# A change to a kernel

A Trainium2 kernel in raw Bass. Each change is traced through the code before it is run; then its result is given, and at the end why.

## The inputs

From the reference program:

~~~python
kernel_name = 'mk_audio_tower_d2_tok_audfeat768_r4_bfa199'
~~~

The reference program's inputs, by name, type and shape:

~~~text
x: float32 [16, 256, 192]
L0_tok_Wqkv: float32 [192, 576]
L0_tok_bqkv: float32 [576]
L0_tok_Wproj: float32 [192, 192]
L0_tok_bproj: float32 [192]
L0_attn_W_qkv: float32 [192, 576]
L0_attn_W_proj: float32 [192, 192]
L0_attn_b_proj: float32 [192]
L0_attn_gamma: float32 [192]
L0_attn_beta: float32 [192]
L0_attn_random_features: float32 [64, 16]
L0_ffn_Wg: float32 [3, 192]
L0_ffn_W1: float32 [3, 192, 768]
L0_ffn_b1: float32 [3, 768]
L0_ffn_W2: float32 [3, 768, 192]
L0_ffn_b2: float32 [3, 192]
L1_attn_A: float32 [192, 16]
L1_attn_W_delta: float32 [192, 192]
L1_attn_delta_bias: float32 [192]
L1_attn_W_B: float32 [3072, 192]
L1_attn_W_C: float32 [3072, 192]
L1_ffn_W1: float32 [128, 192]
L1_ffn_b1: float32 [128]
L1_ffn_W2: float32 [192, 128]
L1_ffn_b2: float32 [192]
L1_ffn_Wo: float32 [192, 192]
L1_ffn_bo: float32 [192]
L1_ffn_gamma: float32 [192]
L1_ffn_beta: float32 [192]
~~~

## The kernel

This version passes the check below. Parts that the changes do not touch are left out, as marked.

~~~python
from contextlib import ExitStack
import concourse.bass as bass
from concourse import mybir
fp32 = mybir.dt.float32
fp16 = mybir.dt.float16
i32 = mybir.dt.int32
ALU = mybir.AluOpType
ACT = mybir.ActivationFunctionType
AX = mybir.AxisListType
NB, NRAW, C = 16, 256, 192
P = 128
CR = C - P
W, NQ = 2, 64
T = W * NQ
H, D = 12, 16
HP = H // 2
VC = 2 * D + 1
M = 64
E, F = 3, 768
FT = F // P
N = 16
I = 128
GB = 4
G = NB // GB
GT = GB * T
# ... lines 26 to 32 left out
A_Q, A_V, A_P = 3 * C, 3 * C + 6 * P, 3 * C + 6 * P + C
STG = 1280
SC = STG // P
NCH = 2 + E + NS // SC
# ... lines 37 to 40 left out
        self.sem, self.per = sem, per
def wait(e, signal, g, k):
    assert 1 <= k <= signal.per, k
    e.wait_ge(signal.sem, g * signal.per + k)
def again(e, signal, g, k, back=1):
# ... lines 46 to 48 left out
def tower(nc, x_t, w_att0, w_att1, w_exp, b_exp, w_scan, tproj_in, tbq_in, tbv_in, rows_in, rf_in, wg_in, w2_in, b2_in,
          a_in, dbias_in, fw1_in, fw2_in, fwo_in, fb_in, out):
    ctx = ExitStack()
    with ctx:
        def sb(name, shape, dt=fp32):
            return ctx.enter_context(nc.sbuf_tensor(name, shape, dt))
        def once(name):
            return ctx.enter_context(nc.semaphore(name))
        def signal(name, per):
            return Signal(ctx.enter_context(nc.semaphore(name)), per)
# ... lines 59 to 63 left out
        pairmask = sb("pairmask", [P, 2, D + 1])
        feat = sb("feat", [P, 4, M])
        featrow = sb("featrow", [P, M])
        tbq_a, tbq_r = sb("tbq_a", [P, 2]), sb("tbq_r", [CR, 2])
        tbv = sb("tbv", [HP * D, 2])
        tproj = sb("tproj", [HP * D, 2, C])
# ... lines 70 to 72 left out
        wg_a, wg_r = sb("wg_a", [P, E]), sb("wg_r", [CR, E])
        w1_h, w1_l = sb("w1_h", [P, E * F], fp16), sb("w1_l", [P, E * F], fp16)
        w1_d = sb("w1_d", [P, E * F], fp16)
        w1_e = sb("w1_e", [P, E * F], fp16)
        b2_row = sb("b2_row", [1, E * C])
        w2 = sb("w2", [P, E * FT * C])
# ... lines 79 to 87 left out
        x_h, x_l = sb("x_h", [P, 2, GT], fp16), sb("x_l", [P, 2, GT], fp16)
        x_d = sb("x_d", [P, 2, GT], fp16)
        x_e = sb("x_e", [P, 2, GT], fp16)
        s_x, s_dt = sb("s_x", [P, 2, GT]), sb("s_dt", [P, 2, GT])
        xn = sb("xn", [P, GB, C + CR])
# ... lines 93 to 97 left out
        t_v = sb("t_v", [P, 2, W * HP, VC])
        p_v = sb("p_v", [P, GB, H, D + 1])
        def carve(arena, layout):
            at, views = 0, []
            for rows_, *dims in layout:
                n = 1
                for d in dims:
                    n *= d
                v = arena[0:rows_, at:at + n]
                if len(dims) == 2:
                    v = v.rearrange("p (a b) -> p a b", b=dims[1])
                elif len(dims) == 3:
                    v = v.rearrange("p (a b c) -> p a b c", b=dims[1], c=dims[2])
                views.append(v)
                at += n
            return views
        t_qa, t_ka = sb("t_qa", [P, W, P]), sb("t_ka", [P, W, P])
        t_qr, t_kr = sb("t_qr", [CR, W, P]), sb("t_kr", [CR, W, P])
        t_qx, t_qxr = t_qa[:, :, 0:NQ], t_qr[:, :, 0:NQ]
        t_qm, t_qmr = sb("t_qm", [P, W, 8, NQ]), sb("t_qmr", [CR, W, 4, NQ])
# ... lines 118 to 127 stand in the diff
        m_l, m_ls, m_e, m_eq = (sb(f"m_{n}", [P, GB, E]) for n in ("l", "ls", "e", "eq"))
        m_mx, m_sum, m_w = sb("m_mx", [P, GB]), sb("m_sum", [P, GB]), sb("m_w", [P, GB])
        m_t = sb("m_t", [P, 2, GB])
        m_idx = sb("m_idx", [P, GB], i32)
        NA_, NW, NH = 3, 3, 3
        scan_arena = sb("scan_arena", [P, (NA_ + NW + NH + 2) * GT])
        s_a, s_w, s_h, s_acc = carve(scan_arena, [(P, NA_, GT), (P, NW, GT), (P, NH, GT), (P, 2, GT)])
        stage, = carve(scan_arena, [(P, 2, 2, STG)])
        rows, fwoT_a, fwoT_r, fw2_a, fw2_r, tbv_b, fb2_a, fb2_r, fb2_ab, fb2_rb, b_stage = carve(arena, [
            (1, ROWS, C), (P, C), (CR, C), (P, I), (CR, I), (HP * D, 2, P), (P, 1), (CR, 1), (P, P), (CR, P), (P, 2, F)])
        k_xa, k_xr, f_h, k_xn = carve(scan_arena, [(P, GT), (CR, GT), (I, GT), (P, GB, C)])
# ... lines 139 to 141 left out
        ps = ctx.enter_context(nc.psum_tensor("ps", [P, 8, 512], fp32))
        def bank(n, rows_=P, a=0, b=512):
            return ps[0:rows_, n, a:b]
# ... lines 145 to 158 left out
                                    signal("t_exp", 3 * GB))
        t_pT, t_pTa, t_pTd = signal("t_pT", 3 * GB), signal("t_pTa", 2 * GB), signal("t_pTd", GB)
        t_ops, t_rden, t_on = signal("t_ops", GB), signal("t_rden", GB), signal("t_on", 2 * GB)
        t_oT, t_oTs, t_y, t_h = signal("t_oT", GB), signal("t_oTs", GB), signal("t_y", GB), signal("t_h", GB)
        gT = signal("gT", 4)
        g_hi, g_lo = signal("g_hi", 8), signal("g_lo", 8)
# ... lines 165 to 172 stand in the diff
                                             signal("m_st", 9), signal("m_ex", 1))
        m_up, m_act, m_dn, m_res = signal("m_up", GB), signal("m_act", 2 * GB), signal("m_dn", GB), signal("m_res", GB)
        s_xc, s_dps, s_zs = signal("s_xc", 2), signal("s_dps", 2), signal("s_zs", 2)
        s_abs, s_exp, s_ln, s_dlt = signal("s_abs", 1), signal("s_exp", 1), signal("s_ln", 1), signal("s_dlt", 1)
        s_as, s_ws, s_wxs, s_a0 = signal("s_as", NT), signal("s_ws", NT), signal("s_wxs", NT), signal("s_a0", NT)
        s_bps, s_cps = signal("s_bps", NT), signal("s_cps", NT)
# ... lines 179 to 183 left out
        f_up, f_rl, f_dn, f_b = signal("f_up", 1), signal("f_rl", 1), signal("f_dn", 2), signal("f_b", 2)
        f_g, f_be, f_out, o_out = signal("f_g", 1), signal("f_be", 1), signal("f_out", 1), signal("o_out", 16)
        CHUNKS = [[(0, j) for j in range(4)], [(1, j) for j in range(4)], [(0, 4), (0, 5), (1, 4), (1, 5)]]
        S_BANK = (1, 2, 1)
        T_BANK = (2, 1, 2)
        ROT = (5, 3, 4)
# ... lines 190 to 197 stand in the diff
            return ((0, 1) if g >= G - 2 and i % 2 else (6, 7))[c]
        def program(attention, middle, scan, setup=None):
# ... lines 200 to 217 stand in the diff
            landed[c % 2] += 16 * (3 if 2 <= c < 2 + E else 1)
            D_STAGE.append(landed[c % 2])
        def chunk_tiles(c):
            if c < 2:
                r = slice(0, A_Q) if c == 0 else slice(A_Q, AW)
                return aw_h[:, r], aw_l[:, r], aw_d[:, r], WS
            if c < 2 + E:
                r = slice(F * (c - 2), F * (c - 1))
                return w1_h[:, r], w1_l[:, r], w1_d[:, r], ES
            r = slice(SC * (c - 2 - E), SC * (c - 1 - E))
# ... lines 228 to 231 left out
        def _(e):
            def load_chunk(c):
                if c >= 2:
                    e.wait_ge(c_hi[c - 2], 2 if c - 2 not in range(2, 2 + E) else 5)
                    e.wait_ge(c_lo[c - 2], 2 if c - 2 not in range(2, 2 + E) else 3)
                if c < 2:
                    src = (w_att0, w_att1)[c]
                elif c < 2 + E:
                    src = w_exp[c - 2, :, :, :]
                else:
                    src = w_scan[c - 2 - E, :, :, :]
                n = src.shape[-1]
                e.dma_start(stage[:, c % 2, :, 0:n], src if c >= 2 else src[:, :, :]).then_inc(d_stage[c % 2], 16)
                if 2 <= c < 2 + E:
# ... lines 246 to 285 left out
            for b, c in enumerate(range(7, NCH)):
# ... lines 287 to 305 left out
        def _(e):
            tt = e.tensor_tensor
# ... lines 308 to 316 left out
            e.affine_select(out=headmask[:, :], in_=headmask[:, :], compare_op=ALU.is_ge, fill=0.0, base=0,
                            pattern=[[-D, 8]], channel_multiplier=1).then_inc(c_mask, 1)
            e.affine_select(out=pairmask[:, :, :], in_=pairmask[:, :, :], compare_op=ALU.is_ge, fill=0.0, base=0,
                            pattern=[[-M, 2], [0, D + 1]], channel_multiplier=1).then_inc(c_mask, 1)
            e.wait_ge(c_mask, 5)
            e.affine_select(out=headmask[:, :], in_=headmask[:, :], compare_op=ALU.is_ge, fill=0.0, base=D - 1,
                            pattern=[[D, 8]], channel_multiplier=-1).then_inc(c_mask, 1)
            e.affine_select(out=pairmask[:, :, :], in_=pairmask[:, :, :], compare_op=ALU.is_ge, fill=0.0, base=M - 1,
                            pattern=[[M, 2], [0, D + 1]], channel_multiplier=-1).then_inc(c_mask, 1)
            e.wait_ge(c_mask, 7)
            tt(halfmask[:, :], headmask[:, 0:4], headmask[:, 4:8], ALU.add).then_inc(c_mask, 1)
            e.memset(minus_half[:, :], -0.5).then_inc(c_mem, 1)
            e.memset(t_v[:, :, :, 2 * D:VC], 1.0).then_inc(c_mem, 1)
            e.memset(p_v[:, :, :, D:D + 1], 1.0).then_inc(c_mem, 1)
            e.wait_ge(c_mem, 6)
            def split_x(g, b):
# ... lines 333 to 340 left out
                tt(tx_l[:, n, :], x_raw[:, 0, :], tx_h[:, n, 0, :], ALU.subtract).then_inc(x_lo.sem, 1)
                tt(tx_e[:, n, :], x_raw[0:CR, 1, :], tx_h[0:CR, n, 1, :], ALU.subtract).then_inc(x_lo.sem, 1)
            def queries(g, b):
# ... lines 344 to 346 left out
                tt(t_qm[:, :, :, :], t_qx[:, :, :].unsqueeze(2).to_broadcast([P, W, 8, NQ]),
                   headmask[:, :].unsqueeze(1).unsqueeze(3).to_broadcast([P, W, 8, NQ]), ALU.mult).then_inc(t_qmask.sem, 1)
                wait(e, t_qmax, g, 2 * b + 2)
                tt(t_qmr[:, :, :, :], t_qxr[:, :, :].unsqueeze(2).to_broadcast([CR, W, 4, NQ]),
                   headmask[0:CR, 0:4].unsqueeze(1).unsqueeze(3).to_broadcast([CR, W, 4, NQ]), ALU.mult).then_inc(t_qmask.sem, 1)
            def rstd(g, k):
                wait(e, ln_aggr, g, GB * (k + 1))
                e.tensor_scalar(ln_ve[:, :], ln_mv[:, :, 1], EPS, None, ALU.add).then_inc(ln_eps.sem, 1)
                wait(e, ln_eps, g, k + 1)
                tt(ln_rs[:, :], ln_ve[:, :], minus_half[:, :], ALU.pow).then_inc(ln_rstd.sem, 1)
            def duplicate(g, k, n):
                wait(e, ln_norm, g, GB * (k + 1))
                e.tensor_copy(xn[:, :, C:C + CR], xn[:, :, P:C]).then_inc(ln_dup.sem, 1)
            def bcast(row):
                return bc[:, row, :].unsqueeze(1).to_broadcast([P, GB, C])
            def attention(g):
                if g == 0:
                    split_x(g, 0)
                split_x(g, 1)
                yield
                yield
                queries(g, 0)
                yield
                for b in range(GB):
                    if b + 2 < GB:
                        split_x(g, b + 2)
                    yield
                    yield
                    yield
                    yield
                    if b + 1 < GB:
                        queries(g, b + 1)
                    yield
                    yield
                    yield
                if g + 1 < G:
                    split_x(g + 1, 0)
                yield
                yield
            def middle(g):
                rstd(g, 0)
                yield
                duplicate(g, 0, 0)
                yield
                for _ in range(7):
                    yield
                wait(e, p_fq, g, HP)
                if g == 0:
                    e.wait_ge(c_bcs, 5)
                tt(p_xb[:, :, :], xn[:, :, 0:C], bcast(R_AB), ALU.add).then_inc(p_xbs.sem, 1)
# ... lines 397 to 403 stand in the diff
                yield
                yield
                yield
                rstd(g, 1)
                yield
                yield
                yield
                rstd(g, 2)
                yield
                duplicate(g, 2, 1)
                yield
                for _ in range(7):
                    yield
                rstd(g, 3)
                yield
                duplicate(g, 3, 2)
                yield
                for _ in range(3):
                    yield
            def add_product(g, k):
# ... lines 424 to 431 left out
                else:
                    tt(s_acc[:, half, :], s_acc[:, half, :], s_h[:, k % NH, :], ALU.add).then_inc(s_sum.sem, 1)
            def weigh(g, i):
# ... lines 435 to 437 left out
                tt(s_w[:, i % NW, :], s_w[:, i % NW, :], s_x[:, i // N1, :], ALU.mult).then_inc(s_wxs.sem, 1)
                e.memset(s_a[:, i % NA_, :].rearrange("p (b t) -> p b t", t=T)[:, :, 0:1], 0.0).then_inc(s_a0.sem, 1)
            def scan_step(g, slot):
# ... lines 441 to 450 left out
                elif tail in (1, 6):
                    k = int(tail == 6)
                    wait(e, kn_aggr, g, GB * (k + 1))
                    e.tensor_scalar(kn_ve[:, :], kn_mv[:, :, 1], EPS, None, ALU.add).then_inc(kn_eps.sem, 1)
                    wait(e, kn_eps, g, k + 1)
                    tt(kn_rs[:, :], kn_ve[:, :], minus_half[:, :], ALU.pow).then_inc(kn_rstd.sem, 1)
                elif tail == 4:
                    wait(e, kn_norm, g, GB)
                    tt(h[:, g % 3, :, :], h[:, g % 3, :, :], bcast(R_FBETA), ALU.add).then_inc(f_be.sem, 1)
            def scan(g):
                for slot in range(S_SEGS):
                    scan_step(g, slot)
                    yield
            program(attention, middle, scan)
        @block.scalar
        def _(e):
            act = e.activation
            def split_chunk(c):
                w_hi, _, w_d, scale = chunk_tiles(c)
# ... lines 470 to 473 left out
                if 2 <= c < 2 + E:
# ... lines 475 to 479 left out
            def evac_qk(g, b, dst_q, dst_k, ps_bank, r, bias, done, made):
# ... lines 481 to 484 left out
                for j, dst in enumerate((dst_q, dst_k)):
                    act(dst[:, :, :].rearrange("p w t -> p (w t)"), bank(ps_bank, r, 256 * j, 256 * j + 256), ACT.Identity,
                        bias=bias[:, j:j + 1], scale=1 / WS).then_inc(done.sem, 1)
            def evac_v(g, b):
# ... lines 489 to 493 left out
                act(t_v[:, b % 2, :, 0:2 * D], bank(0, P, 0, W * C).rearrange("p (n d) -> p n d", d=2 * D), ACT.Copy,
                    scale=1 / WS).then_inc(t_vs.sem, 1)
            def hi_parts(g, n):
                q = g % 2
                wait(e, gT, g, n + 1)
                act(x_h[:, q, :], bank(3), ACT.Copy).then_inc(g_hi.sem, 1)
                act(x_d[:, q, :], bank(4), ACT.Copy).then_inc(g_hi.sem, 1)
            def attention(g):
                def exp_chunk(b, c):
                    wait(e, t_sub, g, 3 * b + c + 1)
                    act(t_p[:, 4 * c:4 * c + 4, :], t_p[:, 4 * c:4 * c + 4, :], ACT.Exp, scale=D ** -0.5).then_inc(t_exp.sem, 1)
                def keep_transposed(b, c):
                    wait(e, t_pT, g, 3 * b + c + 1)
                    act(t_p[:, 4 * c:4 * c + 4, :].rearrange("p a b -> p (a b)"), bank(T_BANK[c]), ACT.Copy).then_inc(t_pTa.sem, 1)
                if g == 0:
                    e.wait_ge(d_tok, 16 * 4)
                    e.wait_ge(c_mem, 6)
                evac_qk(g, 0, t_qa, t_ka, 0, P, tbq_a, t_ea, t_qka)
                yield
                evac_qk(g, 0, t_qr, t_kr, 0, CR, tbq_r, t_er, t_qkr)
                yield
                evac_v(g, 0)
                yield
                for b in range(GB):
                    yield
                    exp_chunk(b, 0)
                    yield
                    exp_chunk(b, 1)
                    yield
                    exp_chunk(b, 2)
                    keep_transposed(b, 0)
                    if b + 1 < GB:
                        evac_qk(g, b + 1, t_qa, t_ka, 0, P, tbq_a, t_ea, t_qka)
                    yield
                    if b + 1 < GB:
                        evac_qk(g, b + 1, t_qr, t_kr, 0, CR, tbq_r, t_er, t_qkr)
                    keep_transposed(b, 1)
                    yield
                    if b + 1 < GB:
                        evac_v(g, b + 1)
                    yield
                    yield
                yield
                yield
            def middle(g):
# ... lines 539 to 542 left out
                for half in range(2):
                    for j in range(3 * half, 3 * half + 3):
                        wait(e, p_qk, g, j + 1)
                        act(p_f[64:P, j, :], ps[64:P, ROT[j % 3], :], ACT.Square, scale=1 / WS).then_inc(p_sq.sem, 1)
                    yield
                for j in range(2):
                    wait(e, p_vps, g, j + 1)
                    act(p_v[:, 2 * j:2 * j + 2, :, 0:D],
                        bank(ROT[j], P, 0, 2 * C).rearrange("p (b n d) -> p b n d", b=2, n=H), ACT.Copy,
                        scale=1 / WS).then_inc(p_vs.sem, 1)
                yield
                for j in range(HP):
                    wait(e, p_fq, g, j + 1)
# ... lines 556 to 569 stand in the diff
                    yield
                hi_parts(g, 2)
                yield
                wait(e, m_st, g, 3)
                act(m_e[:, :, :], m_ls[:, :, :], ACT.Exp).then_inc(m_ex.sem, 1)
                yield
# ... lines 576 to 591 left out
                act(s_u[:, :, :], s_u[:, :, :], ACT.Exp, scale=-1.0).then_inc(s_exp.sem, 1)
# ... lines 593 to 595 left out
            def scan_exp(g, i):
# ... lines 597 to 600 left out
                act(s_a[:, i % NA_, :], s_dt[:, i // N1, :], ACT.Exp, scale=a_all[:, i:i + 1]).then_inc(s_as.sem, 1)
# ... lines 602 to 629 left out
            def scan(g):
                for slot in range(S_SEGS):
                    scan_step(g, slot)
                    yield
            def setup(s):
                for c in SETUP[s]:
                    split_chunk(c)
                    yield
            split_chunk(0)
            program(attention, middle, scan, setup)
        @block.tensor
        def _(e):
            mm, tr = nc.tensor.matmul, nc.tensor.transpose
# ... lines 643 to 648 left out
            mm(bank(5, P, 0, C), one, rows[0:1, R_TPROJ, :], start=True, stop=False)
            for s in range(2):
                mm(bank(5, P, 0, C), tbv_b[:, s, :], tproj[:, s, :], start=False, stop=s == 1)
            mm(bank(5, P, C, 2 * C), one, rows[0:1, R_AB, :], start=True, stop=True)
            for n in (0, 1):
                mm(bank(6, P, C * n, C * n + C), one, rows[0:1, 2 + n, :], start=True, stop=True)
                mm(bank(7, P, C * n, C * n + C), one, rows[0:1, 5 + n, :], start=True, stop=True)
            mm(bank(4, P, 0, C), one, rows[0:1, R_FBO, :], start=True, stop=False)
            mm(bank(4, P, 0, C), fb2_ab[:, :], fwoT_a[:, :], start=False, stop=False)
            mm(bank(4, P, 0, C), fb2_rb[:, :], fwoT_r[:, :], start=False, stop=True)
            mm(bank(4, P, C, 2 * C), fw2_a[:, :], fwoT_a[:, :], start=True, stop=False)
            mm(bank(4, P, C, 2 * C), fw2_r[:, :], fwoT_r[:, :], start=False, stop=True).then_inc(c_bcast, 1)
            def split_mm(o, a, b):
                mm(o, a[0], b[0], start=True, stop=False)
                mm(o, a[0], b[1], start=False, stop=False)
                mm(o, a[1], b[0], start=False, stop=False)
                mm(o, a[2], b[2], start=False, stop=False)
                return mm(o, a[3], b[3], start=False, stop=True)
# ... lines 667 to 687 left out
            def values(g, b):
                wait(e, t_er, g, 2 * b + 2)
                for w in range(W):
                    last = split_mm(bank(0, P, C * w, C * w + C), raw_x(b, P * w, P), weights(2 * C, C))
                last.then_inc(t_vps.sem, 1)
            def out_transposed(g, b):
                wait(e, t_on, g, 2 * b + 2)
                for w in range(W):
                    last = tr(bank(0, HP * D, P * w, P * w + P), t_o[:, HP * w:HP * w + HP, :].rearrange("p a b -> p (a b)"), ident[:, :])
                last.then_inc(t_oT.sem, 1)
            def out_projected(g, b):
                wait(e, t_oTs, g, b + 1)
                for s in range(2):
                    last = mm(bank(0, P, 0, C), t_ot[:, s, :, :], tproj[:, s, :], start=s == 0, stop=s == 1)
                last.then_inc(t_y.sem, 1)
            def scores(g, b, c):
# ... lines 704 to 714 left out
                for k, (w, j) in enumerate(CHUNKS[c]):
                    o = bank(S_BANK[c], P, P * k, P * k + P)
                    if j < 4:
                        last = mm(o, t_qm[:, w, 2 * j:2 * j + 2, :], t_ka[:, w, :], start=True, stop=True)
                    else:
                        last = mm(o, t_qmr[:, w, 2 * j - 8:2 * j - 6, :], t_kr[:, w, :], start=True, stop=True)
                last.then_inc(t_s.sem, 1)
            def weights_transposed(g, b, c):
# ... lines 723 to 727 left out
                for k in range(4):
                    last = tr(bank(T_BANK[c], P, P * k, P * k + P), t_p[:, 4 * c + k, :], ident[:, :])
                last.then_inc(t_pT.sem, 1)
            def weighted_values(g, b):
# ... lines 732 to 734 left out
                for c in range(3):
# ... lines 736 to 739 left out
                    for k, (w, j) in enumerate(CHUNKS[c]):
                        n = w * HP + j
                        last = mm(bank(0, P, VC * n, VC * n + VC), t_p[:, 4 * c + k, :], t_v[:, b % 2, n, :], start=True, stop=True)
                last.then_inc(t_ops.sem, 1)
            def to_channels(src):
                for b in range(GB):
                    tr(bank(3, P, T * b, T * b + T), src[:, b, 0:P], ident[:, :])
                for b in range(GB):
                    last = tr(bank(4, P, T * b, T * b + T), src[:, b, P:C + CR], ident[:, :])
                return last
            def attention(g):
                if g == 0:
                    e.wait_ge(c_lo[0], 2)
                    e.wait_ge(c_hi[0], 2)
                    e.wait_ge(c_bcs, 5)
                queries_keys_a(g, 0)
                yield
                queries_keys_r(g, 0)
                yield
                values(g, 0)
                yield
                for b in range(GB):
                    scores(g, b, 0)
                    scores(g, b, 1)
                    if b:
                        out_transposed(g, b - 1)
                    yield
                    scores(g, b, 2)
                    yield
                    if b:
                        out_projected(g, b - 1)
                    weights_transposed(g, b, 0)
                    yield
                    if b + 1 < GB:
                        queries_keys_a(g, b + 1)
                    weights_transposed(g, b, 1)
                    yield
                    if b + 1 < GB:
                        queries_keys_r(g, b + 1)
                    weights_transposed(g, b, 2)
                    yield
                    if b + 1 < GB:
                        values(g, b + 1)
                    yield
                    weighted_values(g, b)
                    yield
                out_transposed(g, GB - 1)
                yield
                out_projected(g, GB - 1)
                yield
            def middle(g):
# ... lines 791 to 799 left out
                to_channels(xn).then_inc(gT.sem, 1)
# ... lines 801 to 803 left out
                if g == 0:
                    for c in range(1, 2 + E):
# ... lines 806 to 809 left out
                def qk_tile(j):
# ... lines 811 to 813 left out
                    split_mm(bank(ROT[j % 3]), weights(A_Q + P * j, P), group_x(q, 0, GT)).then_inc(p_qk.sem, 1)
# ... lines 815 to 820 left out
                for b in range(GB):
# ... lines 822 to 824 left out
                    last = split_mm(bank(ROT[b // 2], P, C * (b % 2), C * (b % 2) + C), group_x(q, T * b, T), weights(A_V, C))
                    if b % 2:
                        last.then_inc(p_vps.sem, 1)
                yield
                for j in range(HP):
# ... lines 830 to 836 left out
                    mm(bank(ROT[(j + 2) % 3]), feat[:, 2 * (j % 2):2 * (j % 2) + 2, :], p_f[:, j // 2, :], start=True,
                       stop=True).then_inc(p_fq.sem, 1)
                    if j % 2:
                        yield
                def features_k(b):
                    if b:
                        wait(e, p_ek, g, b)
                    else:
                        wait(e, p_eq, g, HP)
                    for j in range(3):
                        last = mm(bank(3 + j // 2, P, 256 * (j % 2), 256 * (j % 2) + 256), p_f[:, 3 + j, T * b:T * b + T],
                                  feat[:, :, :], start=True, stop=True)
                    last.then_inc(p_fk.sem, 1)
                features_k(0)
                yield
# ... lines 852 to 872 stand in the diff
                yield
                wait(e, g_hi, g, 4)
                wait(e, g_lo, g, 4)
                for b in range(GB):
                    last = split_mm(bank(ROT[b // 2], P, C * (b % 2), C * (b % 2) + C), group_x(q, T * b, T), weights(A_P, C))
                    if b % 2:
                        last.then_inc(p_pr.sem, 1)
                for _ in range(6):
                    yield
                wait(e, ln_dup, g, 2)
                to_channels(xn).then_inc(gT.sem, 1)
                yield
                wait(e, m_prod, g, 2)
                wait(e, g_hi, g, 6)
                wait(e, g_lo, g, 6)
                mm(bank(5, P, 0, GB * E), ones[:, :], m_pa[:, :, :], start=True, stop=False)
                mm(bank(5, P, 0, GB * E), ones[0:CR, :], m_pr[:, :, :], start=False, stop=True).then_inc(m_log.sem, 1)
                yield
# ... lines 891 to 898 stand in the diff
                        at = bass.ds(chosen[b] * F + P * f, P)
                        last = split_mm(bank(3 + f // 4, P, P * (f % 4), P * (f % 4) + P),
                                        (w1_h[:, at], w1_l[:, at], w1_d[:, at], w1_e[:, at]), group_x(q, T * b, T, P))
                    last.then_inc(m_up.sem, 1)
                def down(b):
                    wait(e, m_act, g, 2 * (b + 1))
# ... lines 905 to 907 left out
                    for f in range(FT):
                        mm(o, m_h[:, b % 2, P * f:P * f + P], w2[:, bass.ds(chosen[b] * (FT * C) + C * f, C)],
                           start=f == 0, stop=False)
                    mm(o, one, b2_row[0:1, bass.ds(chosen[b] * C, C)], start=False, stop=True).then_inc(m_dn.sem, 1)
# ... lines 912 to 922 left out
                to_channels(xn).then_inc(gT.sem, 1)
# ... lines 924 to 934 left out
            def scan_product(o, n, q):
                return split_mm(o, (sw_h[:, n, :], sw_l[:, n, :], sw_d[:, n, :], sw_d[0:CR, n, :]), group_x(q, 0, GT))
            def scan_b(g, i):
# ... lines 938 to 943 left out
                elif i == 0:
                    again(e, f_b, g, 2)
                    again(e, f_rl, g, 1)
                    if g == 0:
                        e.wait_ge(c_bcs, 5)
                        for c in range(2 + E, NCH):
# ... lines 950 to 960 left out
            def scan_step(g, slot):
# ... lines 962 to 970 left out
                elif tail == 0:
                    wait(e, s_sum, g, NT)
                    wait(e, s_pr, g, NT)
                    for b in range(GB):
                        o, c = C * (b % 2), slice(T * b, T * b + T)
                        tr(bank(6 + b // 2, P, o, o + P), s_acc[:, 0, c], ident[:, :])
                        last = mm(bank(6 + b // 2, P, o + P, o + C), s_acc[:, 1, c], fold[:, :], start=True, stop=True)
                        if b % 2:
                            last.then_inc(s_yT.sem, 1)
                elif tail == 3:
                    wait(e, kn_norm, g, GB)
                    for b in range(GB):
                        tr(bank(6, P, T * b, T * b + T), k_xn[:, b, 0:P], ident[:, :])
                    for b in range(GB):
                        last = tr(bank(7, CR, T * b, T * b + T), k_xn[:, b, P:C], ident[:, :])
                    last.then_inc(kT.sem, 1)
                elif tail == 4:
                    wait(e, kTa, g, 1)
                    wait(e, kTr, g, 1)
                    mm(bank(6), fw1_a[:, :], k_xa[:, :], start=True, stop=False)
                    mm(bank(6), fw1_r[:, :], k_xr[:, :], start=False, stop=True).then_inc(f_up.sem, 1)
                elif tail == 5:
                    wait(e, f_rl, g, 1)
                    for b in range(GB):
                        last = mm(bank((7, 6)[b // 2], P, C * (b % 2), C * (b % 2) + C), f_h[:, T * b:T * b + T], fw21[:, :],
                                  start=True, stop=True)
                        if b % 2:
                            last.then_inc(f_dn.sem, 1)
            def scan(g):
                for slot in range(S_SEGS):
                    scan_step(g, slot)
                    yield
            program(attention, middle, scan)
        @block.vector
        def _(e):
            tt, ts, stt = e.tensor_tensor, e.tensor_scalar, e.scalar_tensor_tensor
# ... lines 1007 to 1012 left out
            tt(tbv_b[:, :, :], tbv[:, :].unsqueeze(2).to_broadcast([HP * D, 2, P]),
               ones[0:HP * D, :].unsqueeze(1).to_broadcast([HP * D, 2, P]), ALU.mult).then_inc(c_cols, 1)
            ts(fb2_ab[:, :], ones[:, :], fb2_a[:, 0:1], None, ALU.mult).then_inc(c_cols, 1)
            ts(fb2_rb[:, :], ones[0:CR, :], fb2_r[:, 0:1], None, ALU.mult).then_inc(c_cols, 1)
            e.wait_ge(c_ident, 2)
            tt(fold[:, :], ident[:, 0:CR], ident[:, CR:P], ALU.add).then_inc(c_ra, 1)
# ... lines 1019 to 1021 left out
            ts(ra_all[:, :], a_all[:, :], WS, None, ALU.mult).then_inc(c_ra, 1)
            tt(feat[:, :, :], featrow[:, :].unsqueeze(1).to_broadcast([P, 4, M]),
               halfmask[:, :].unsqueeze(2).to_broadcast([P, 4, M]), ALU.mult).then_inc(c_feat, 1)
            e.wait_ge(c_ra, 2)
            e.reciprocal(ra_all[:, :], ra_all[:, :]).then_inc(c_ra, 1)
# ... lines 1027 to 1034 left out
            def split_chunk(c):
# ... lines 1036 to 1038 left out
                e.wait_ge(c_hi[c], 2 if not 2 <= c < 2 + E else 5)
                stt(out=w_lo, in0=stage[:, c % 2, 0, 0:n], scalar=scale, in1=w_hi, op0=ALU.mult, op1=ALU.subtract).then_inc(c_lo[c], 1)
                stt(out=w_d[64:P], in0=stage[64:P, c % 2, 1, 0:n], scalar=scale, in1=w_d[64:P], op0=ALU.mult,
                    op1=ALU.subtract).then_inc(c_lo[c], 1)
                if 2 <= c < 2 + E:
                    r = slice(F * (c - 2), F * (c - 1))
                    stt(out=w1_e[96:97, r], in0=b_stage[96:97, c % 2, :], scalar=scale, in1=w1_e[96:97, r],
                        op0=ALU.mult, op1=ALU.subtract).then_inc(c_lo[c], 1)
# ... lines 1047 to 1053 left out
            def ln_apply(g, k, dst, src, mv, rs, aggr, rstd, norm):
                wait(e, aggr, g, GB * (k + 1))
                wait(e, rstd, g, k + 1)
                for b in range(GB):
                    ts(dst[:, b, 0:C], src[:, b, :], mv[:, b, 0:1], rs[:, b:b + 1], ALU.subtract, ALU.mult).then_inc(norm.sem, 1)
            def moments(g, k, src, ready):
                ln_moments(g, k, src, ln_st, ln_mv, ln_stats, ln_aggr, ready)
            def apply(g, k, src):
                ln_apply(g, k, xn, src, ln_mv, ln_rs, ln_aggr, ln_rstd, ln_norm)
            def lo_parts(g, n):
                q = g % 2
                wait(e, g_hi, g, 2 * n + 2)
                tt(x_l[:, q, :], bank(3), x_h[:, q, :], ALU.subtract).then_inc(g_lo.sem, 1)
                tt(x_e[0:CR, q, :], bank(4, CR), x_d[0:CR, q, :], ALU.subtract).then_inc(g_lo.sem, 1)
            def query_max(g, b):
                wait(e, t_ea, g, 2 * b + 2)
                tt(t_qx[:, :, :], t_qa[:, :, 0:NQ], t_qa[:, :, NQ:P], ALU.max).then_inc(t_qmax.sem, 1)
                wait(e, t_er, g, 2 * b + 2)
                tt(t_qxr[:, :, :], t_qr[:, :, 0:NQ], t_qr[:, :, NQ:P], ALU.max).then_inc(t_qmax.sem, 1)
            def transposed_out(g, b):
                wait(e, t_oT, g, b + 1)
                e.tensor_copy(t_ot[:, :, :, :].rearrange("p s w q -> p w s q"),
                              bank(0, HP * D, 0, W * P).rearrange("p (w s q) -> p w s q", w=W, s=2)).then_inc(t_oTs.sem, 1)
            def pooled(g, b):
# ... lines 1078 to 1080 left out
                tt(h[:, g % 3, b, :], bank(0, P, 0, C), bc[:, R_TPROJ, :], ALU.add).then_inc(t_h.sem, 1)
            def attention(g):
                def less_max(b, c):
# ... lines 1084 to 1091 left out
                    tt(t_p[:, r, :], chunk, t_mx[:, r].unsqueeze(2).to_broadcast([P, 4, P]), ALU.subtract).then_inc(t_sub.sem, 1)
# ... lines 1093 to 1096 left out
                for b in range(GB):
# ... lines 1098 to 1115 left out
                    o = bank(0, P, 0, W * HP * VC).rearrange("p (n c) -> p n c", c=VC)
                    e.reciprocal(t_rd[:, :], o[:, :, 2 * D]).then_inc(t_rden.sem, 1)
# ... lines 1118 to 1120 left out
                    for s in range(2):
                        r = slice(64 * s, 64 * s + 64)
                        tt(t_o[r, :, :], o[r, :, D * s:D * s + D], t_rd[r, :].unsqueeze(2).to_broadcast([64, W * HP, D]),
                           ALU.mult).then_inc(t_on.sem, 1)
# ... lines 1125 to 1129 left out
            def middle(g):
# ... lines 1131 to 1138 left out
                for half in range(2):
                    for j in range(3 * half, 3 * half + 3):
                        wait(e, p_qk, g, j + 1)
                        ts(p_f[0:64, j, :], ps[0:64, ROT[j % 3], :], 1 / WS, None, ALU.mult).then_inc(p_cp.sem, 1)
                    yield
                for _ in range(5):
# ... lines 1145 to 1168 stand in the diff
                for j in range(2):
                    wait(e, p_pr, g, j + 1)
                    stt(out=p_y[:, 2 * j:2 * j + 2, :], in0=bank(ROT[j], P, 0, 2 * C).rearrange("p (b c) -> p b c", b=2),
                        scalar=1 / WS, in1=p_xb[:, 2 * j:2 * j + 2, :], op0=ALU.mult, op1=ALU.add).then_inc(p_ys.sem, 1)
                yield
                moments(g, 1, p_y, lambda b: wait(e, p_ys, g, b // 2 + 1))
# ... lines 1175 to 1178 left out
                tt(p_y[:, :, :], xn[:, :, 0:C], bc[:, R_AG, :].unsqueeze(1).to_broadcast([P, GB, C]), ALU.mult).then_inc(p_g.sem, 1)
                wait(e, p_g, g, 1)
                wait(e, p_be, g, 1)
                tt(hg, hg, p_y[:, :, :], ALU.add).then_inc(p_h.sem, 1)
# ... lines 1183 to 1193 left out
                for o, a, wg, r in ((m_pa, m_ma, wg_a, P), (m_pr, m_mr, wg_r, CR)):
                    tt(o[:, :, :], a[:, :].unsqueeze(2).to_broadcast([r, GB, E]), wg[:, :].unsqueeze(1).to_broadcast([r, GB, E]),
                       ALU.mult).then_inc(m_prod.sem, 1)
# ... lines 1197 to 1199 left out
                ts(m_l[:, :, :], bank(5, P, 0, GB * E).rearrange("p (b x) -> p b x", b=GB), 1.0 / T, None, ALU.mult).then_inc(m_st.sem, 1)
# ... lines 1201 to 1203 left out
                tt(m_ls[:, :, :], m_l[:, :, :], m_mx[:, :].unsqueeze(2).to_broadcast([P, GB, E]), ALU.subtract).then_inc(m_st.sem, 1)
                wait(e, m_st, g, 3)
                ts(m_eq[:, :, :], m_ls[:, :, :], 0.0, None, ALU.is_equal).then_inc(m_st.sem, 1)
                wait(e, m_st, g, 4)
                ts(m_t[:, 0, :], m_eq[:, :, 0], -1.0, 1.0, ALU.mult, ALU.add).then_inc(m_st.sem, 1)
                ts(m_t[:, 1, :], m_eq[:, :, 1], -1.0, 2.0, ALU.mult, ALU.add).then_inc(m_st.sem, 1)
                wait(e, m_st, g, 6)
                tt(m_idx[:, :], m_t[:, 0, :], m_t[:, 1, :], ALU.mult).then_inc(m_st.sem, 1)
# ... lines 1212 to 1215 left out
                e.reciprocal(m_w[:, :], m_sum[:, :]).then_inc(m_st.sem, 1)
                yield
                for b in range(GB):
                    wait(e, m_st, g, 9)
                    wait(e, m_dn, g, b + 1)
                    stt(out=h[:, g % 3, b, :], in0=bank(5, P, 0, C), scalar=m_w[:, b:b + 1], in1=h[:, g % 3, b, :],
                        op0=ALU.mult, op1=ALU.add).then_inc(m_res.sem, 1)
# ... lines 1223 to 1233 left out
                for s in range(2):
                    wait(e, s_dps, g, s + 1)
                    ts(s_z[:, s, :], bank((5, 3)[s]), 1.0 / WS, dbias[:, s:s + 1], ALU.mult, ALU.add).then_inc(s_zs.sem, 1)
# ... lines 1237 to 1240 left out
                stt(out=s_dt[:, :, :], in0=s_z[:, :, :], scalar=0.0, in1=s_u[:, :, :], op0=ALU.max, op1=ALU.add).then_inc(s_dlt.sem, 1)
                yield
            def tile_bx(g, i):
# ... lines 1244 to 1246 left out
                stt(out=w, in0=bank(scan_bank(g, i, 0)), scalar=ra_all[:, i:i + 1], in1=w, op0=ALU.mult, op1=ALU.mult).then_inc(s_bx.sem, 1)
            def tile_scan(g, i):
# ... lines 1249 to 1254 left out
                e.tensor_tensor_scan(s_h[:, i % NH, :], s_a[:, i % NA_, :], s_w[:, i % NW, :], 0.0, ALU.mult, ALU.add).then_inc(s_hs.sem, 1)
            def tile_product(g, k):
# ... lines 1257 to 1259 left out
                stt(out=st, in0=bank(scan_bank(g, k, 1)), scalar=1.0 / WS, in1=st, op0=ALU.mult, op1=ALU.mult).then_inc(s_pr.sem, 1)
            def scan_step(g, slot):
# ... lines 1262 to 1269 left out
                elif tail == 0:
                    for j in range(2):
                        wait(e, s_yT, g, j + 1)
                        tt(hg[:, 2 * j:2 * j + 2, :], hg[:, 2 * j:2 * j + 2, :],
                           bank(6 + j, P, 0, 2 * C).rearrange("p (b c) -> p b c", b=2), ALU.add).then_inc(s_res.sem, 1)
# ... lines 1275 to 1281 left out
                elif tail == 5:
                    for j in range(2):
                        wait(e, f_dn, g, j + 1)
                        tt(k_y[:, 2 * j:2 * j + 2, :], bank((7, 6)[j], P, 0, 2 * C).rearrange("p (b c) -> p b c", b=2),
                           bc[:, R_FBO, :].unsqueeze(1).to_broadcast([P, 2, C]), ALU.add).then_inc(f_b.sem, 1)
# ... lines 1287 to 1290 left out
                elif tail == 8:
                    wait(e, kn_norm, g, 2 * GB)
                    tt(k_y[:, :, :], k_xn[:, :, :], bc[:, R_FG, :].unsqueeze(1).to_broadcast([P, GB, C]), ALU.mult).then_inc(f_g.sem, 1)
                    wait(e, f_g, g, 1)
                    wait(e, f_be, g, 1)
                    tt(k_y[:, :, :], hg, k_y[:, :, :], ALU.add).then_inc(f_out.sem, 1)
            def scan(g):
                for slot in range(S_SEGS):
                    scan_step(g, slot)
                    yield
            def setup(s):
                for c in SETUP[s]:
                    split_chunk(c)
                    yield
            split_chunk(0)
            program(attention, middle, scan, setup)
def kernel(**inputs):
# ... lines 1308 to 1352 left out
    for name, v in ins.items():
        v = np.ascontiguousarray(v)
        arrays[f"in_{name}_dram"] = v
        args.append(nc.dram_tensor(f"in_{name}_dram", v.shape, _mybir.dt.from_np(v.dtype), kind="ExternalInput").ap())
    args.append(nc.dram_tensor("out_0_dram", (NB, T, C), _mybir.dt.float32, kind="ExternalOutput").ap())
# ... lines 1358 to 1360 left out
~~~

## The check

Each version is built for the chip and then run in the instruction-level simulator with its race detector on. The run must end, and the outputs must be finite and agree with the reference within bounds. A version can fail by a data race, a semaphore race, a deadlock, NaN or inf, wrong values, a read of memory that it has not written, or a refusal by the build. The simulator fills memory that was never written with NaN and refuses most reads of bytes that still belong to an earlier tile.

## Change 1, to the kernel above

~~~diff
--- before.py
+++ after.py
@@ -118,10 +118,13 @@
         t_mx, t_rd = sb("t_mx", [P, W * HP]), sb("t_rd", [P, W * HP])
         t_p = sb("t_p", [P, W * HP, P])
         t_o, t_ot = sb("t_o", [P, W * HP, D]), sb("t_ot", [HP * D, 2, W, NQ])
-        arena = sb("arena", [P, (6 + HP) * GT + 2 * H * M + 2 * (HP * 2 * (D + 1) + 2 * H)])
-        p_f, p_qp, p_kp, p_kv, p_n, p_r = carve(arena, [
-            (P, 6, GT), (P, HP, GT), (P, 2, H * M), (P, 2, HP, 2 * (D + 1)), (P, 2, H), (P, 2, H)])
+        KV = HP * 2 * (D + 1)
+        arena = sb("arena", [P, (6 + HP) * GT + 2 * H * M + 2 * KV + 2 * GB * H])
+        p_f, p_qp, p_kp, p_kv1, p_n, p_r = carve(arena, [
+            (P, 6, GT), (P, HP, GT), (P, 2, H * M), (P, 2, HP, 2 * (D + 1)), (P, GB, H), (P, GB, H)])
+        p_kv0, = carve(arena, [(P, 2, HP, 2 * (D + 1))])
         p_y, p_xb = carve(arena, [(P, GB, C), (P, GB, C)])
+        p_kv = [p_kv0[:, 0, :, :], p_kv0[:, 1, :, :], p_kv1[:, 0, :, :], p_kv1[:, 1, :, :]]
         m_h, s_z, s_u = carve(arena, [(P, 2, F), (P, 2, GT), (P, 2, GT)])
         m_ma, m_mr = sb("m_ma", [P, GB]), sb("m_mr", [CR, GB])
         m_pa, m_pr = sb("m_pa", [P, GB, E]), sb("m_pr", [CR, GB, E])
@@ -165,8 +168,8 @@
         p_qk, p_sq, p_cp = signal("p_qk", 6), signal("p_sq", 6), signal("p_cp", 6)
         p_vps, p_vs, p_xbs = signal("p_vps", 2), signal("p_vs", 2), signal("p_xbs", 1)
         p_fq, p_eq, p_fk, p_ek = signal("p_fq", HP), signal("p_eq", HP), signal("p_fk", GB), signal("p_ek", GB)
-        p_kvp, p_kvs, p_num = signal("p_kvp", GB), signal("p_kvs", GB), signal("p_num", GB)
-        p_den, p_rec, p_att, p_dup = signal("p_den", GB), signal("p_rec", GB), signal("p_att", GB), signal("p_dup", 1)
+        p_kvp, p_kvs, p_num = signal("p_kvp", GB), signal("p_kvs", GB), signal("p_num", 2)
+        p_den, p_rec, p_att, p_dup = signal("p_den", 1), signal("p_rec", 1), signal("p_att", GB), signal("p_dup", 1)
         p_pr, p_ys, p_g, p_be, p_h = (signal("p_pr", 2), signal("p_ys", 2), signal("p_g", 1), signal("p_be", 1),
                                       signal("p_h", 1))
         m_mean, m_prod, m_log, m_st, m_ex = (signal("m_mean", 2), signal("m_prod", 2), signal("m_log", 1),
@@ -190,8 +193,9 @@
         TAIL = 9
         S_SEGS = 2 * NT + TAIL
         T_TIMES = [3, 2, 2] + GB * [3, 3, 3, 3, 3, 3, 3] + [2, 2]
-        M_TIMES = ([3, 4, 5] + [4, 5, 3, 2, 2, 2, 2] + 2 * GB * [3] + [5, 4] + [3, 2, 3, 3, 3]
+        M_TIMES = ([3, 4, 5] + [4, 5, 3, 2, 2, 2, 2] + GB * [4] + [5] + [5, 4] + [3, 2, 3, 3, 3]
                    + [6, 3, 6] + GB * [5] + [4, 3, 6, 3, 6])
+        T_LEAD, M_LEAD, S_LEAD = 0, 4, 10
         S_TIMES = 2 * NT * [1.3] + [3, 4, 2, 3, 4, 4, 3, 2, 3]
         SETUP = (range(1, 7), range(7, NCH))
         def scan_bank(g, i, c):
@@ -200,18 +204,18 @@
             for s in range(G + 2):
                 threads = []
                 if s < G:
-                    threads.append((attention(s), T_TIMES))
+                    threads.append((attention(s), T_TIMES, T_LEAD))
                 if 0 <= s - 1 < G:
-                    threads.append((middle(s - 1), M_TIMES))
+                    threads.append((middle(s - 1), M_TIMES, M_LEAD))
                 if s >= 2:
-                    threads.append((scan(s - 2), S_TIMES))
+                    threads.append((scan(s - 2), S_TIMES, S_LEAD))
                 if setup and s < 2:
-                    threads.append((setup(s), len(SETUP[s]) * [1]))
-                order = sorted((sum(times[:k]) / sum(times), t, k) for t, (_, times) in enumerate(threads)
+                    threads.append((setup(s), len(SETUP[s]) * [1], 0))
+                order = sorted(((lead + sum(times[:k])) / (lead + sum(times)), t, k) for t, (_, times, lead) in enumerate(threads)
                                for k in range(len(times)))
                 for _, t, _ in order:
                     next(threads[t][0])
-                for thread, _ in threads:
+                for thread, _, _ in threads:
                     assert next(thread, "end") == "end"
         D_STAGE, landed = [], [0, 0]
         for c in range(NCH):
@@ -397,7 +401,7 @@
                 wait(e, t_h, g, GB)
                 hg = h[:, g % 3, :, :]
                 tt(hg, hg, bcast(R_ABETA), ALU.add).then_inc(p_be.sem, 1)
-                for _ in range(8):
+                for _ in range(5):
                     yield
                 wait(e, p_att, g, GB)
                 e.tensor_copy(xn[:, :, C:C + CR], xn[:, :, P:C]).then_inc(p_dup.sem, 1)
@@ -556,14 +560,14 @@
                     act(p_qp[:, j, :], bank(ROT[(j + 2) % 3]), ACT.Exp).then_inc(p_eq.sem, 1)
                     if j % 2:
                         yield
-                for k in range(9):
-                    if k % 2 == 0 and k < 8 or k == 0:
-                        b = k // 2
-                        wait(e, p_fk, g, b + 1)
-                        if b >= 2:
-                            wait(e, p_kvp, g, b - 1)
-                        act(p_kp[:, b % 2, :], ps[:, 3:5, :].rearrange("p a b -> p (a b)")[:, 0:H * M], ACT.Exp).then_inc(p_ek.sem, 1)
-                    yield
+                for b in range(GB):
+                    wait(e, p_fk, g, b + 1)
+                    if b >= 2:
+                        wait(e, p_kvp, g, b - 1)
+                    act(p_kp[:, b % 2, :], ps[:, 3:5, :].rearrange("p a b -> p (a b)")[:, 0:H * M], ACT.Exp).then_inc(p_ek.sem, 1)
+                    yield
+                yield
+                yield
                 hi_parts(g, 1)
                 yield
                 for _ in range(6):
@@ -852,21 +856,24 @@
                 for b in range(GB):
                     wait(e, p_ek, g, b + 1)
                     wait(e, p_vs, g, 2)
-                    if b:
-                        wait(e, p_att, g, b)
+                    if b >= 2:
+                        wait(e, p_kvs, g, b - 1)
                     for j in range(HP):
-                        last = mm(bank(5, P, 34 * j, 34 * j + 34), p_kp[:, b % 2, P * j:P * j + P],
+                        last = mm(bank(5, P, 256 * (b % 2) + 34 * j, 256 * (b % 2) + 34 * j + 34), p_kp[:, b % 2, P * j:P * j + P],
                                   p_v[:, b, 2 * j:2 * j + 2, :], start=True, stop=True)
                     last.then_inc(p_kvp.sem, 1)
                     if b + 1 < GB:
                         features_k(b + 1)
                     yield
-                    wait(e, p_kvs, g, b + 1)
+                wait(e, p_kvs, g, GB)
+                wait(e, p_ek, g, GB)
+                for b in range(GB):
                     for j in range(HP):
-                        last = mm(bank(5, P, 256 + 34 * j, 256 + 34 * j + 34), p_qp[:, j, T * b:T * b + T],
-                                  p_kv[:, b % 2, j, :], start=True, stop=True)
-                    last.then_inc(p_num.sem, 1)
-                    yield
+                        o = 256 * (b % 2) + 34 * j
+                        last = mm(bank(3 + b // 2, P, o, o + 34), p_qp[:, j, T * b:T * b + T], p_kv[b][:, j, :], start=True, stop=True)
+                    if b % 2:
+                        last.then_inc(p_num.sem, 1)
+                yield
                 wait(e, p_dup, g, 1)
                 wait(e, p_ek, g, GB)
                 to_channels(xn).then_inc(gT.sem, 1)
@@ -891,8 +898,9 @@
                 wait(e, m_st, g, 7)
                 if g == 0:
                     e.wait_ge(d_moe, 16 * 4)
-                chosen = [e.value_load(m_idx[0:1, b:b + 1], min_val=0, max_val=E - 1) for b in range(GB)]
+                chosen = []
                 def up(b):
+                    chosen.append(e.value_load(m_idx[0:1, b:b + 1], min_val=0, max_val=E - 1))
                     if b:
                         wait(e, m_act, g, 2 * b)
                     for f in range(FT):
@@ -1145,24 +1153,25 @@
                     yield
                 for b in range(GB):
                     wait(e, p_kvp, g, b + 1)
-                    if b >= 2:
-                        wait(e, p_num, g, b - 1)
-                    tt(p_kv[:, b % 2, :, :], bank(5, P, 0, 204).rearrange("p (j c) -> p j c", c=34),
+                    if b == 0:
+                        wait(e, p_fq, g, HP)
+                    tt(p_kv[b], bank(5, P, 256 * (b % 2), 256 * (b % 2) + KV).rearrange("p (j c) -> p j c", c=34),
                        pairmask[:, :, :].rearrange("p a b -> p (a b)").unsqueeze(1).to_broadcast([P, HP, 34]),
                        ALU.mult).then_inc(p_kvs.sem, 1)
                     yield
-                    wait(e, p_num, g, b + 1)
-                    num = bank(5, P, 256, 460).rearrange("p (n c) -> p n c", c=D + 1)
-                    ts(p_n[:, b % 2, :], num[:, :, D], M * 1e-6, None, ALU.add).then_inc(p_den.sem, 1)
-                    wait(e, p_den, g, b + 1)
-                    e.reciprocal(p_r[:, b % 2, :], p_n[:, b % 2, :]).then_inc(p_rec.sem, 1)
-                    wait(e, p_rec, g, b + 1)
-                    if b == 0:
-                        wait(e, p_xbs, g, 1)
-                        wait(e, gT, g, 1)
-                    tt(xn[:, b, 0:C].rearrange("p (n d) -> p n d", n=H), num[:, :, 0:D],
-                       p_r[:, b % 2, :].unsqueeze(2).to_broadcast([P, H, D]), ALU.mult).then_inc(p_att.sem, 1)
-                    yield
+                wait(e, p_num, g, 2)
+                num = (ps[:, 3:5, :].rearrange("p a (b c) -> p (a b) c", c=256)[:, :, 0:KV]
+                       .rearrange("p b (n c) -> p b n c", c=D + 1))
+                ts(p_n[:, :, :], num[:, :, :, D], M * 1e-6, None, ALU.add).then_inc(p_den.sem, 1)
+                wait(e, p_den, g, 1)
+                e.reciprocal(p_r[:, :, :], p_n[:, :, :]).then_inc(p_rec.sem, 1)
+                wait(e, p_rec, g, 1)
+                wait(e, p_xbs, g, 1)
+                wait(e, gT, g, 1)
+                for b in range(GB):
+                    tt(xn[:, b, 0:C].rearrange("p (n d) -> p n d", n=H), num[:, b, :, 0:D],
+                       p_r[:, b, :].unsqueeze(2).to_broadcast([P, H, D]), ALU.mult).then_inc(p_att.sem, 1)
+                yield
                 lo_parts(g, 1)
                 yield
                 wait(e, p_xbs, g, 1)
~~~

### Trace

1. The hunks, in order.
- Arena: p_n and p_r grow to (P, GB, H). The old p_kv becomes p_kv1, p_kv0 is carved at offset 0, and p_kv is a list of four views. KV = 204.
- Signals: p_num per 2, p_den and p_rec per 1.
- M_TIMES gets GB*[4]+[5] in place of 2*GB*[3]. Leads 0, 4, 10 are added.
- program: the sort key includes the lead.
- GpSimd middle: 8 yields become 5.
- ScalarE middle: the exp loop into p_kp runs over b, then two yields.
- TensorE middle: kv matmuls go to bank 5 at column 256*(b%2), and the p_att wait becomes a p_kvs wait for b >= 2. Numerator matmuls move to banks 3 and 4 after the loop.
- TensorE experts: value_load moves into up(b).
- VectorE middle: p_kv[b] is written from bank 5, then one normalisation runs over banks 3 and 4.

2. Segment counts. M_TIMES loses 8 entries and gains 5, a change of -3. GpSimd goes from 8 to 5. TensorE and VectorE go from 8 to 4+1 = 5. ScalarE goes from 9 to 4+2 = 6. Every engine loses 3, so the "end" assertion in program holds. All engines use the same sort, so they interleave alike.

3. Arena layout, in fp32 elements, GT = 512. p_f 0..3072, p_qp 3072..6144, p_kp 6144..7680, p_kv1 7680..8088, p_n 8088..8136, p_r 8136..8184. The declared size is 12*512 + 1536 + 408 + 96 = 8184, which matches. Growth is 48 elements. p_kv0 covers 0..408, inside p_f[:, 0, :] (0..512) and p_y (0..768); p_xb is 768..1536.

4. Does p_kv0 overwrite live data in p_f[:, 0, :]? TensorE reads `p_f[:, j // 2, :]` for j = 0, 1 and increments p_fq. VectorE runs `wait(e, p_fq, g, HP)` at b = 0, before the write. `features_k` reads only `p_f[:, 3 + j, ...]`, from 1536 upward. The earlier writers p_sq and p_cp feed those matmuls, so they precede p_fq. Closed by the p_fq wait.

5. Later users of 0..408. p_y is written after `wait(e, p_pr, ...)`. The p_pr matmuls follow the numerator matmuls on TensorE, and the Trainium skill, "TensorE: Matmul & The Clock Gate", states that matmuls start and end in program order. The reads of p_kv0 are therefore finished. p_kv1 for group g is written after p_kvp of g, which comes later on TensorE than the numerators of g-1.

6. Bank 5, the kv loop by hand. In the old code, `wait(e, p_att, g, b)` stood before kv(b). It implied that VectorE had finished all of its reads of bank 5 for trip b-1. That wait is removed.
- b = 0: TensorE waits p_ek 1 and p_vs 2, writes columns 0..204, and raises p_kvp to 1. It then runs features_k(1) into banks 3 and 4 after p_ek 1.
- VectorE b = 0: waits p_kvp 1, reads `bank(5, P, 0, 204)`, and raises p_kvs to 1.
- b = 1: TensorE waits `p_ek 2` and `p_vs 2` only, since `if b >= 2` skips the p_kvs wait. It writes columns 256..460 of bank 5 on all 128 partitions.
- Does p_ek 2 imply p_kvs 1? ScalarE's exp(1) waits p_fk 2 only. p_fk 2 comes from features_k(1), which waited p_ek 1. No VectorE signal is on that chain.
- b = 2: TensorE waits p_kvs 1 and writes 0..204, while VectorE may be reading 256..460 for b = 1, because p_kvs 2 is not awaited.
- b = 3: TensorE waits p_kvs 2 and writes 256..460, while VectorE may be reading 0..204 for b = 2.

7. What that means. The bytes are ordered: the write at trip b waits for the read of the same columns at trip b-2. The bank is not. The Trainium skill, "PSUM — Partial Sum Buffer", states that a TensorE write and a VectorE read in the same bank and quadrant collide even at disjoint columns, and that the guard must be by bank. On trips 1, 2 and 3 a TensorE write to bank 5 and a VectorE read of bank 5 over the same four quadrants have no order between them. This is a PSUM bank conflict, first at g = 0, b = 1.

8. Did the old code leave the same gap? Old kv(b) waited p_att b. The old numerator write at 256.. waited p_kvs b+1, after VectorE's read of 0..204. VectorE's numerator reads ended at p_att b+1, before the next kv write. Bank 5 was fully serialised between the two engines, so this overlap is new. The written bits are not at issue, since each matmul has start=True and stop=True and the bits govern accumulation only.

9. Could timing separate them? kv(1) needs features_k(1) and a 768-column exp first, which usually outlasts one VectorE multiply. VectorE also carries attention and scan segments of other groups, which can delay its read. In either case no semaphore gives the order, and the check asks for that order.

10. Numerators in banks 3 and 4. TensorE waits `p_kvs GB` and `p_ek GB`, so ScalarE's last read of `ps[:, 3:5, :]` is done and all four p_kv views are written. Trip b lands at bank 3+b//2, column 256*(b%2)+34j, at most 460. p_num rises at b = 1 and b = 3, giving 2 per group. VectorE waits 2 before any read.

11. The num view. `p a (b c) -> p (a b) c` with c = 256 gives index 0 = bank 3 column 0, 1 = bank 3 column 256, 2 = bank 4 column 0, 3 = bank 4 column 256. This matches the writes, and 204 = 12*17. Only written columns are read. Each instruction has one PSUM input. The `ts` spans two banks, as the ScalarE exp does, with a (4, 12) free shape equal to p_n.

12. After the numerators. `to_channels(xn)` writes banks 3 and 4 after `wait(e, p_dup, g, 1)`, and p_dup follows `wait(e, p_att, g, GB)`, so VectorE's reads are done. p_den and p_rec waits at k = 1 fit per = 1. The xn writes keep the p_xbs and gT waits. p_n and p_r of the next group are written long after p_att, through p_num. The projection into ROT[0] = bank 5 follows p_kvs GB. These close.

13. p_kp slots. exp(b) for b >= 2 waits p_kvp b-1, the reader of slot b%2. Unchanged in effect.

14. value_load in up(b). `wait(e, m_st, g, 7)` precedes the first up. chosen[b] is appended before its use, provided up is called in rising b; the calling lines 912 to 922 are left out.

15. Leads. They shift middle and scan against attention on every queue. Waits inside one thread point to earlier or equal segments in the changed lines. The waits between threads (lines around scan_b, scan_bank, again) are mostly left out, so a deadlock or arena race from the shift cannot be shown.

16. Weighing. Counts, shapes, space and the p_kv0 alias close. The unordered TensorE write and VectorE read of bank 5 arises in every group, whatever the schedule, from printed lines. It is met in the middle of group 0, at b = 1, before any output exists. The forecast is a data race as a PSUM bank conflict on bank 5. A pass would need the detector to judge PSUM by bytes alone, where `wait(e, p_kvs, g, b - 1)` would suffice.

Verdict before the run: it fails with a data race (chance of passing: 24 in 100).

### Result

The version failed with a data race.

~~~text
PsumBankConflict: PSUM bank conflict (core 0): PE WRITE(ps) and the earlier DVE READ(ps) both use PSUM bank 5, partitions 0-31, and nothing orders them: the earlier instruction is DVE instruction #122 and engine PE is only synchronized with DVE instructions through #121.
Prior Instruction I-8858 : DVE TensorTensor wait:S[p_fq]>=6 out=[dt.float32@arena_set:[[8184, 128], [1, 204]]] in=[dt.float32@ps_set+2560:[[4096, 128], [1, 204]], dt.float32@pairmask_set:[[34, 128], [0, 6], [1, 34]]] op=AluOpType.mult  update:S[p_kvs]++1
Current Instruction I-2883 :  PE Matmult wait:S[p_vs]>=2 out=[dt.float32@ps_set+2816:[[4096, 128], [1, 34]]] in=[dt.float32@p_v_set+204:[[816, 128], [1, 34]], dt.float32@arena_set+6912:[[8184, 128], [1, 128]]] start_tensor_calc=True stop_tensor_calc=True tile_size=(128, 128) tile_position=(0, 0) 
~~~

## Trying a fix

Steps 6 and 7 found it: the PE write at `ps_set+2816` is column 256 of bank 5, trip 1, unordered with DVE #122's read at `+2560`, trip 0. Alternating columns share one bank, so each later trip needs `p_kvs` at b, the read just before it.

~~~diff
--- before.py
+++ after.py
@@ -857,6 +857,6 @@
                     wait(e, p_ek, g, b + 1)
                     wait(e, p_vs, g, 2)
-                    if b >= 2:
-                        wait(e, p_kvs, g, b - 1)
+                    if b:
+                        wait(e, p_kvs, g, b)
                     for j in range(HP):
                         last = mm(bank(5, P, 256 * (b % 2) + 34 * j, 256 * (b % 2) + 34 * j + 34), p_kp[:, b % 2, P * j:P * j + P],
~~~

Before trip b writes bank 5, VectorE has now finished reading trip b-1, so trips 1, 2 and 3 are all ordered by bank. VectorE's read needs only the preceding `p_kvp`, already issued by TensorE, so no cycle arises and no count changes. Steps 10 to 12 order banks 3 and 4 around the numerators. The remaining risk is a fault hidden so far in the leads, the grown arena or the later `value_load`, whose partners are partly left out. Chance of passing: 86 in 100.

The patched version passed the check.

The run confirms that the patched version passes in the simulator; it was not run on a chip. The patch cures the fault and keeps the change, but gives up the overlap of a kv write with the previous VectorE read. The 256-column split now overlaps nothing. The forecast says VectorE's read "needs only the preceding `p_kvp`"; at b = 0 it also runs `wait(e, p_fq, g, HP)`, which adds no cycle.

## Why change 1 failed

The deciding rule is in the message and in the Trainium skill, "PSUM — Partial Sum Buffer": two engines in one bank and quadrant collide even at disjoint columns. The original kernel was protected by `wait(e, p_att, g, b)`. By that page a run on the chip would go wrong where the two accesses overlap in time: PSUM_COLLISION, status 1004, and mostly wrong data for the reader.

The trace in hindsight. Step 6 decided it, and step 7 supplied the bank rule. The result settles step 16's doubt: between two engines the detector judges PSUM by bank and quadrant, not by bytes alone. The patched version keeps the leads, the p_kv0 alias and the moved value_load, and its pass shows no fault from them in the simulator, so what steps 4, 14 and 15 left open did no harm there. Step 14 rested on left-out calling lines, step 15 on left-out waits between threads, and step 4's claim about p_sq and p_cp on left-out waits. The overlaps at b = 2 and b = 3 were not reached in the failing run. Step 16's "in every group, whatever the schedule" claimed too much: TensorE and ScalarE also wait, in the attention and scan segments between these lines, for signals that lead back to VectorE, and in another schedule or group such a wait could give the order. The run shows the missing order for group 0, trip 1.

To carry over. When a change double-buffers a PSUM result by column offset inside one bank, or loosens a wait from trip b-1 to trip b-2, check that every two accesses by different engines to that bank and quadrant are ordered, directly or through a chain of waits, and not only those to the same columns.
